# A change to a kernel

A Trainium2 kernel in raw Bass. Each change is traced through the code before it is run; then its result is given, and at the end why.

## The inputs

From the reference program:

~~~python
kernel_name = 'mk_adj_ffn_d2_adj_r2_f5fae4'
~~~

The reference program's inputs, by name, type and shape:

~~~text
x: float32 [1354, 256]
adj: float32 [1354, 1354]
L0_gnn_W: float32 [256]
L0_ffn_ln1_g: float32 [256]
L0_ffn_ln1_b: float32 [256]
L0_ffn_ln2_g: float32 [256]
L0_ffn_ln2_b: float32 [256]
L0_ffn_wq: float32 [256, 256]
L0_ffn_bq: float32 [256]
L0_ffn_wk: float32 [256, 256]
L0_ffn_bk: float32 [256]
L0_ffn_wv: float32 [256, 256]
L0_ffn_bv: float32 [256]
L0_ffn_wo: float32 [256, 256]
L0_ffn_bo: float32 [256]
L0_ffn_router_w: float32 [256, 8]
L0_ffn_router_b: float32 [8]
L0_ffn_w1: float32 [8, 256, 1024]
L0_ffn_b1: float32 [8, 1024]
L0_ffn_w2: float32 [8, 1024, 256]
L0_ffn_b2: float32 [8, 256]
L1_gnn_W: float32 [256, 256]
L1_gnn_attn_l: float32 [256, 1]
L1_gnn_attn_r: float32 [256, 1]
L1_ffn_Wg: float32 [256, 8]
L1_ffn_bg: float32 [8]
L1_ffn_W1: float32 [8, 256, 1024]
L1_ffn_b1: float32 [8, 1024]
L1_ffn_W2: float32 [8, 1024, 256]
L1_ffn_b2: float32 [8, 256]
~~~

## The kernel

This version passes the check below. Parts that the changes do not touch are left out, as marked.

~~~python
from contextlib import ExitStack
import numpy as np
import concourse.bass as bass
from concourse import mybir
F32 = mybir.dt.float32
F32R = mybir.dt.float32r
BF16 = mybir.dt.bfloat16
I32 = mybir.dt.int32
ALU = mybir.AluOpType
ACT = mybir.ActivationFunctionType
AX_X = mybir.AxisListType.X
P = 128
N = 1354
D = 256
DT = D // P
T = -(-N // P)
NP = T * P
LAST = N - (T - 1) * P
H = 8
DK = D // H
QC = 340
# ... lines 22 to 27 stand in the diff
CAP = int(np.ceil(N * 1.6 / E))
CAPP = CAP + CAP % 2
CT = -(-CAPP // P)
# ... lines 31 to 41 left out
SCALE = float(1.0 / np.sqrt(np.float32(DK)))
# ... lines 43 to 70 left out
def build_program(nc, a, out):
    with ExitStack() as ctx:
        base = -(-nc.sbuf_base // 32) * 32
        top = nc.sbuf_top
        cursor = [base]
        offsets = {}
        def place(name, shape, dtype=F32, parts=P):
            offsets[name] = cursor[0]
            size = int(np.prod(shape)) * (2 if dtype == BF16 else 4)
            t = nc.alloc_sbuf_tensor_at(name, [parts] + list(shape), dtype, offset=cursor[0])
            cursor[0] += -(-size // 32) * 32
            assert cursor[0] <= top, (name, cursor[0], top)
            return t
# ... lines 84 to 87 left out
        nat = place("nat", [T, D])
        nt = place("nt", [DT, NP])
        const = place("const", [C_END])
        ones = place("ones", [P])
# ... lines 92 to 94 left out
        rows = place("rows", [3, D])
# ... lines 96 to 132 left out
        zeros = place("zeros", [D])
        arena = cursor[0]
        assert arena + E * W1COLS * 4 <= top, (arena, top)
        w_l1 = place("w_l1", [E, W1COLS])
        half_l1 = arena + 4 * W1COLS * 4
        cursor[0] = arena
        adj0 = [place(f"adj0_{i}", [NP]) for i in range(3)]
# ... lines 140 to 156 stand in the diff
        cursor[0] = offsets["expo0"]
# ... lines 158 to 169 stand in the diff
        w_lo = [place(f"w_lo{i}", [B1AT], F32R) for i in range(2)]
        b_l0 = [place(f"b_l0_{i}", [FT + DT]) for i in range(2)]
        xs_t_all = place("xs_t_all", [DT, CAPP])
# ... lines 173 to 178 left out
        cursor[0] = offsets["nt"]
        h_hi = place("h_hi", [FT, CAPP], F32R)
        assert cursor[0] <= offsets["const"]
        cursor[0] = arena
# ... lines 183 to 197 left out
        assert cursor[0] <= half_l1
        cursor[0] = offsets["wgt0"]
        elu_exp = place("elu_exp", [GA * D])
        assert cursor[0] <= offsets["wgt_keep"]
        ident = const[:, C_ID:C_ID + P]
        valid = const[:, C_VALID:C_VALID + T]
# ... lines 204 to 209 stand in the diff
        y1t = place("y1t", [D])
        assert cursor[0] <= offsets["w_graph"]
        cursor[0] = offsets["nt"]
        h1pre = place("h1pre", [F])
        h1 = place("h1", [FT, P])
        assert cursor[0] <= offsets["const"]
        comb_t = lgt
        ps = ctx.enter_context(nc.psum_tensor("ps", [P, 8, 512], F32))
        def normed_dve(k, t=T - 1):
            return (k - 1) * ((T + 1) // 2) + t // 2 + 1
        def normed_act(k, t=T - 1):
            return (k - 1) * (T // 2) + (t + 1) // 2
# ... lines 222 to 229 stand in the diff
            return ctx.enter_context(nc.semaphore(name))
        s_x = [sem(f"x_loaded{n}") for n in range(len(X_PARTS))]
        s_x1 = sem("graph0_added")
# ... lines 233 to 255 left out
        s_v_ps = sem("v_product_done")
        s_vz = sem("v_pad_zeroed")
        s_v = sem("v_ready")
        s_v_st = [sem(f"v_stack_loaded{i}") for i in range(2)]
        s_stack = [sem(f"qk_stack_loaded{i}") for i in range(2)]
        s_kone = sem("k_ones_ready")
        s_s1 = sem("scores_for_max_done")
        s_mx = sem("chunk_max_ready")
        s_mq = sem("max_stats_step")
        s_hl = sem("neg_max_ready")
        s_mt = sem("neg_max_transposed")
        s_mrow = sem("neg_max_rows_ready")
        s_mload = [sem(f"neg_max_loaded{i}") for i in range(2)]
# ... lines 269 to 286 stand in the diff
        s_lgt = sem("router_rows_ready")
        s_lg_ps = sem("router_transposed")
        s_lg = sem("logits_ready")
# ... lines 290 to 304 left out
        s_hlo = sem("hidden_low_ready")
# ... lines 306 to 308 left out
        s_h0 = sem("h0_ready")
        s_y0_ps = sem("y0_product_done")
        s_yt = sem("y0_t_ready")
        s_yo_ps = sem("y0_transposed")
        s_yo = sem("y0_ready")
        s_ys = [sem(f"ys0_written{i}") for i in range(2)]
# ... lines 315 to 361 left out
        qk_chunks = [(hi_d, lo_d, mt, c) for hi_d, lo_d in ((q_hi_d, q_lo_d), (k_hi_d, k_lo_d))
                     for mt in range(DT) for c in range(QB)]
        w_l0_b2 = [b[:, FT:FT + DT] for b in b_l0]
        W1 = slice(0, DT * F)
# ... lines 366 to 394 stand in the diff
                sp.dma_start(x_res[:, lo:hi, :], a["x"][lo * P:hi * P, :].rearrange("(t p) d -> p t d", p=P)).then_inc(s_x[n], 16)
            sp.dma_start(const[:, :], a["const"]).then_inc(s_const, 16)
            sp.dma_start(rows[:, :, :].rearrange("p a d -> p (a d)"),
                         a["rows"].partition_broadcast(P)).then_inc(s_const, 16)
# ... lines 399 to 401 left out
            for name, dst in (("vecs", vecs[:, :]), ("w_attn", w_attn[:, :, :, :]), ("w_graph", w_graph[:, :, 0:D]),
                              ("w_graph_t", w_graph_t[:, :, :]), ("attn_lr", attn_lr[:, :, :]),
                              ("w_router", w_router[:, :, :, :]), ("b2_l1", b2_l1[:, :])):
                sp.dma_start(dst, a[name]).then_inc(s_wts, 16)
# ... lines 406 to 414 left out
            sp.dma_start(xs0_d.rearrange("(k p) d -> p k d", p=P),
                         zeros[:, None, :].to_broadcast([P, SLOTS0 // P, D])).then_inc(s_zfill, 16)
            sp.dma_start(xs1_d.rearrange("(k p) d -> p k d", p=P),
                         zeros[:, None, :].to_broadcast([P, TILES1, D])).then_inc(s_zfill, 16)
# ... lines 419 to 421 left out
            for n, (hi_d, lo_d, mt, c) in enumerate(qk_chunks):
                there = (slice(mt * P, mt * P + P), slice(c * NC4, c * NC4 + NC4))
# ... lines 424 to 429 left out
            def load_stack(k, h):
                for b, src in enumerate((q_hi_d, q_hi_d, q_lo_d)):
                    sp.dma_start(q_st[k].bitcast(F32)[b * DK:(b + 1) * DK, :],
                                 src[bass.ds(h * DK, DK), :]).then_inc(s_stack[k], 16)
                for b, src in enumerate((k_hi_d, k_lo_d, k_hi_d)):
# ... lines 435 to 443 stand in the diff
                             m_rows.bitcast(F32)[:, :]).then_inc(s_mload[k], 16)
            load_stack(0, 0)
            load_stack(1, 1)
            sp.wait_ge(s_v, T)
# ... lines 448 to 491 stand in the diff
                sp.dma_start(xs0[k][0:CREM, CT - 1, :],
                             xs0_d[bass.ds(e * CAPP + (CT - 1) * P, CREM), :]).then_inc(s_xs0[k], 16)
# ... lines 494 to 496 left out
            def experts(i, last):
                for k in range(2):
                    e = i * 2 + k
                    if not last:
                        sp.wait_ge(s_w1lo, e + 1)
                        sp.wait_ge(s_w2lo, e + 1)
                        sp.dma_start(w_l0[k][:, :], a["w_l0"][bass.ds(e + 2, 1), :, :]
# ... lines 504 to 506 left out
                    sp.wait_ge(s_yo, PRIMED + e + 1)
                    sp.dma_start(ys0_d[bass.ds(e * CAPP, (CT - 1) * P), :].rearrange("(c p) d -> p c d", p=P),
                                 y0[k][:, 0:CT - 1, :]).then_inc(s_ys[k], 16)
                    sp.dma_start(ys0_d[bass.ds(e * CAPP + (CT - 1) * P, CREM), :],
                                 y0[k][0:CREM, CT - 1, :]).then_inc(s_ys[k], 16)
# ... lines 512 to 514 left out
            sp.wait_ge(s_y0_ps, PRIMED + E)
# ... lines 516 to 533 left out
            def store_y1(t):
                sp.wait_ge(s_y1, PRIMED + t + 1)
                sp.dma_start(ys1_d[bass.ds(t * P, P), :], y1t[:, :]).then_inc(s_y1o, 16)
            with sp.Fori(0, TILES1 - 3) as t:
                store_y1(t)
                sp.wait_ge(s_x1_ps, t + 3)
                sp.dma_start(x1t[:, :], xs1_d[bass.ds(t * P + 3 * P, P), :]).then_inc(s_x1l, 16)
# ... lines 541 to 547 left out
            sp.dma_start(out[(T - 1) * P:N, :], x_res[0:LAST, T - 1, :]).then_inc(s_out, 16)
            sp.wait_ge(s_out, 4 * 16)
        @block.gpsimd
        def _(pool):
            for s in primed:
# ... lines 553 to 573 stand in the diff
                                   ALU.subtract).then_inc(s_w2lo, 1)
            second_low(0, 0)
# ... lines 576 to 579 left out
            for t in range(T):
                pool.indirect_dma_start(
                    out=xs0_d[:, :], out_offset=bass.IndirectOffsetOnAxis(ap=idx[:, 0, t:t + 1], axis=0),
                    in_=nat[:, t, :], in_offset=None, bounds_check=SLOTS0 - 1, oob_is_err=False).then_inc(s_scat, 16)
            pool.wait_ge(s_u2, T)
            pool.tensor_tensor(x_res[:, :, :], x_res[:, :, :], u[:, :, :], ALU.add).then_inc(s_x1u, 1)
            pool.wait_ge(s_scat, 16 * T)
            pool.memset(nat[:, :, :], 0.0).then_inc(s_gz, 1)
# ... lines 588 to 592 left out
            for k in range(2):
                pool.wait_ge(s_ys[k], PRIMED + 32 * (E // 2))
# ... lines 595 to 609 left out
            pool.memset(nat[:, :, :], 0.0).then_inc(s_gz, 1)
            pool.memset(u[:, :, :], 0.0).then_inc(s_gz, 1)
            pool.wait_ge(s_gz, 3)
            pool.wait_ge(s_y1o, PRIMED + 16 * TILES1)
# ... lines 614 to 620 left out
        def _(act):
# ... lines 622 to 624 left out
            def turned(r, g, b):
                for n in range(3):
                    lo, hi = 4 * n * P, min(4 * n + 4, T) * P
                    act.wait_ge(s_tr, 6 * r + 2 * n + 1)
                    if g is None:
                        act.activation(nt[:, 0, lo:hi], ps[:, 2 * n, 0:hi - lo], ACT.Identity).then_inc(s_tr_act, 1)
                    else:
                        act.activation(nt[:, 0, lo:hi], ps[:, 2 * n, 0:hi - lo], ACT.Identity,
                                       bias=vecs[:, b:b + 1], scale=vecs[:, g:g + 1]).then_inc(s_tr_act, 1)
            def normed(k, src, dst):
                act.wait_ge(s_rstd, k)
                for t in range(1, T, 2):
                    act.activation(dst[:, t, :], src[:, t, :], ACT.Identity, bias=shift[:, t:t + 1],
                                   scale=rstd[:, t:t + 1]).then_inc(s_norm_act, 1)
# ... lines 639 to 645 left out
            for n, (hi_d, lo_d, mt, c) in enumerate(qk_chunks):
# ... lines 647 to 650 left out
                pads = v == V_BK and c == QB - 1
                real = N - c * NC4 if pads else NC4
                last = act.activation(proj[n % 2][:, 0:real], ps[:, n % 8, 0:real], ACT.Identity,
                                      bias=vecs[:, v + mt:v + mt + 1])
                if pads:
                    last = act.activation(proj[n % 2][:, real:NC4], ps[:, (n - c) % 8, 0:NC4 - real], ACT.Identity,
                                          bias=vecs[:, v + mt:v + mt + 1])
                last.then_inc(s_qk_raw, 1)
# ... lines 659 to 682 stand in the diff
            turned(1, V_G2, V_B2)
            act.wait_ge(s_lg, 2)
            act.activation(probs[:, :, :], lg[:, :, :], ACT.Exp).then_inc(s_pexp, 1)
            def expert0(i, k, more):
                e = i * 2 + k
                act.wait_ge(s_w1lo, e + 1)
                for f in range(FT):
                    act.wait_ge(s_h0_ps, e * FT + (f + 1))
                    act.wait_ge(s_hlo, PRIMED + e * FT + max(f - 1, 0))
                    act.activation(h0[f % 2][:, :], ps[:, 2 + f % 2, 0:CAPP], ACT.Gelu,
                                   bias=b_l0[k][:, f:f + 1]).then_inc(s_h0, 1)
                if more:
                    act.wait_ge(s_y0_ps, PRIMED + e)
# ... lines 696 to 712 left out
            act.activation(fg[:, 1, :], agap[:, :], ACT.Exp, scale=0.2).then_inc(s_pqfg, 1)
# ... lines 714 to 718 left out
            def positive(j, k):
                act.activation(wgt[k][:, :], pq_rows[:, 0, :], ACT.Identity,
                               scale=fg[:, 0, bass.ds(j, 1)]).then_inc(s_t1, 1)
# ... lines 722 to 740 left out
            def gelu1(t):
# ... lines 742 to 744 left out
                for f in range(FT):
                    last = act.activation(h1[:, f, :], ps[:, 4 + f // 4, (f % 4) * P:(f % 4 + 1) * P],
# ... lines 747 to 751 left out
        def _(pe):
            def turn(r, k):
                for n in range(3):
                    pe.wait_ge(s_norm_dve, normed_dve(k, min(4 * n + 3, T - 1)))
                    pe.wait_ge(s_norm_act, normed_act(k, min(4 * n + 3, T - 1)))
                    for c in range(DT):
                        for t in range(4 * n, min(4 * n + 4, T)):
                            last = pe.transpose(ps[:, 2 * n + c, (t - 4 * n) * P:(t - 4 * n + 1) * P],
                                                nat[:, t, c * P:(c + 1) * P], ident)
                        last.then_inc(s_tr, 1)
# ... lines 762 to 782 left out
            for n, (hi_d, lo_d, mt, c) in enumerate(qk_chunks):
# ... lines 784 to 786 left out
                for kt in range(DT):
                    mm = pe.matmul(ps[:, n % 8, 0:NC4], w[:, kt, mt * P:(mt + 1) * P],
                                   nt[:, kt, c * NC4:(c + 1) * NC4], start=kt == 0, stop=kt == DT - 1)
                mm.then_inc(s_qk_ps, 1)
            for t in range(T):
                if t < 8:
                    pe.wait_ge(s_qk_raw, 8 + 4 * (t // 4) + 4)
                else:
                    pe.wait_ge(s_v, t - 7)
                for kt in range(DT):
# ... lines 797 to 807 stand in the diff
                pe.transpose(ps[0:2 * T, 0, 0:P], m_hl.bitcast(F32)[:, :], ident).then_inc(s_mt, 1)
            def scores(i, g, free=False):
                (k, m) = divmod(g % (2 * UNITS), UNITS)
                half, kt = divmod(m, T)
                if m == 0:
                    pe.wait_ge(s_mload[k], (i + g // (2 * UNITS)) * 16 + 16)
                if not free:
                    pe.wait_ge(s_exp, PRIMED + i * (2 * UNITS) + (g - 1))
                for c in range(2):
                    at = half * HALF + c * QC
# ... lines 818 to 882 stand in the diff
                    mm = pe.matmul(ps[:, t % 8, 0:D], nt[:, kt, t * P:(t + 1) * P], w_attn[:, 3, kt, :],
                                   start=kt == 0, stop=kt == DT - 1)
                mm.then_inc(s_wo, 1)
            def route(layer):
                for c in range(QB):
                    for kt in range(DT):
                        mm = pe.matmul(ps[0:E, 2 + c, 0:NC4], w_router[:, layer, kt, :],
                                       nt[:, kt, c * NC4:(c + 1) * NC4], start=kt == 0, stop=kt == DT - 1)
# ... lines 891 to 983 left out
            for n in range(3):
                w = (min(4 * n + 4, T) - 4 * n) * P
                for c in range(2):
                    at = c * T + 4 * n
# ... lines 988 to 1031 left out
            def up1(t):
# ... lines 1033 to 1035 left out
                for b in range(2):
                    for kt in range(DT):
                        at = kt * F + b * 512
# ... lines 1039 to 1048 left out
            def down1(t):
# ... lines 1050 to 1052 left out
                for f in range(FT):
                    at = DT * F + f * D
# ... lines 1055 to 1072 left out
        def _(dve):
            steps = [0]
            def step(ins):
                steps[0] += 1
                ins.then_inc(s_step, 1)
                dve.wait_ge(s_step, steps[0])
# ... lines 1079 to 1087 left out
            def moments():
                for t in range(T):
                    last = dve.bn_aggr(mv[:, t, :], stats[:, t, :])
# ... lines 1091 to 1094 left out
            def normed(src, dst, masked=False):
# ... lines 1096 to 1098 left out
                for t in range(0, T, 2):
                    last = apply(t, src, dst)
                    if masked and t == T - 1:
                        step(last)
                        last = dve.tensor_scalar(dst[:, t, :], dst[:, t, :], valid[:, t:t + 1], None, ALU.mult)
                    last.then_inc(s_norm_dve, 1)
            def turned(r, g, b):
                for n in range(3):
                    lo, hi = 4 * n * P, min(4 * n + 4, T) * P
                    dve.wait_ge(s_tr, 6 * r + 2 * n + 2)
                    src = ps[:, 2 * n + 1, 0:hi - lo]
                    if g is None:
                        dve.tensor_copy(nt[:, 1, lo:hi], src).then_inc(s_tr_dve, 1)
                    else:
                        dve.tensor_scalar(nt[:, 1, lo:hi], src, vecs[:, g + 1:g + 2], vecs[:, b + 1:b + 2],
                                          ALU.mult, ALU.add).then_inc(s_tr_dve, 1)
            for n, (lo, hi) in enumerate(X_PARTS):
                dve.wait_ge(s_x[n], 16)
                for t in range(lo, hi):
                    last = dve.bn_stats(stats[:, t, :], x_res[:, t, :])
# ... lines 1119 to 1121 left out
            for t in range(T):
                dve.wait_ge(s_norm_dve, normed_dve(1, t))
                dve.wait_ge(s_norm_act, normed_act(1, t))
                dve.tensor_tensor(nat[:, t, :], nat[:, t, :], rows[:, 2, :], ALU.mult).then_inc(s_hid, 1)
# ... lines 1126 to 1129 left out
            for b in range(6):
                w = min(2, T - 2 * b)
                dve.tensor_tensor(x_res[:, 2 * b:2 * b + w, :], x_res[:, 2 * b:2 * b + w, :],
                                  ps[:, b, 0:w * D].rearrange("p (t d) -> p t d", d=D), ALU.add).then_inc(s_x1, 1)
            for t in range(T):
                dve.wait_ge(s_x1, t // 2 + 1)
                last = dve.bn_stats(stats[:, t, :], x_res[:, t, :])
# ... lines 1137 to 1142 left out
            step(dve.tensor_tensor(rstd[:, :], shift[:, :], rstd_u[:, :], ALU.mult))
            minus_mean(rstd_u, shift_u)
            minus_mean(rstd, shift).then_inc(s_rstd, 1)
            for t in range(0, T, 2):
                apply(t, x_res, nat).then_inc(s_norm_dve, 1)
            dve.wait_ge(s_wts, WTS)
            turned(0, V_G1, V_B1)
            for n in range(len(qk_chunks)):
                dve.wait_ge(s_qk_raw, n + 1)
                if n >= 2:
                    dve.wait_ge(s_qk_out[n % 2], 32 * (n // 2))
                dve.tensor_copy(proj_hi[n % 2][:, :], proj[n % 2][:, :]).then_inc(s_qk_hi, 1)
# ... lines 1155 to 1173 stand in the diff
                dve.wait_ge(s_mq, h * 3 + 1)
                dve.tensor_scalar(negm[:, :], negm[:, :], -1.0, None, ALU.mult).then_inc(s_mq, 1)
                dve.wait_ge(s_mt, h)
                dve.wait_ge(s_mq, h * 3 + 2)
                dve.tensor_copy(m_hl[:, 0:T], negm[:, :]).then_inc(s_mq, 1)
# ... lines 1179 to 1232 stand in the diff
            turned(1, V_G2, V_B2)
            def over_e(v):
                return v[:, :, None].to_broadcast([P, T, E])
            def choose(layer):
                dve.wait_ge(s_lgt_ps, layer + 1)
                dve.tensor_scalar(lgt[:, :].rearrange("e (c n) -> e c n", c=QB), ps[0:E, 2:6, 0:NC4],
                                  vecs[0:E, V_RB + layer:V_RB + layer + 1], None, ALU.add).then_inc(s_lgt, 1)
# ... lines 1240 to 1242 left out
                step(dve.tensor_reduce(top1[:, :], lg[:, :, :], AX_X, ALU.max))
                step(dve.tensor_tensor(lg[:, :, :], lg[:, :, :], over_e(top1), ALU.subtract))
# ... lines 1245 to 1258 left out
            def row_number(dst, n):
                step(dve.tensor_scalar(skip[:, :], dst[:, :], 0.0, FAR, ALU.is_equal, ALU.mult))
                step(dve.tensor_tensor(skip[:, :], skip[:, :], dst[:, :], ALU.add))
                dve.tensor_scalar(idx[:, n, :], skip[:, :], -1.0, None, ALU.add).then_inc(s_idx, 1)
# ... lines 1263 to 1272 left out
            def xs_t(e):
                dve.wait_ge(s_xt_ps, e + 1)
                for c in range(DT):
                    last = dve.tensor_scalar(xs_t_all[:, c, :], ps[:, c, 0:CAPP], vecs[:, V_G2 + c:V_G2 + c + 1],
# ... lines 1277 to 1293 left out
            def expert0(i, k, first=False, more=True):
# ... lines 1295 to 1310 left out
                for c in range(DT):
                    last = dve.tensor_scalar(y0_t[:, c, :], ps[:, 4 + c, 0:CAPP], w_l0_b2[k][:, c:c + 1], None, ALU.add)
# ... lines 1313 to 1381 left out
            def elu(n, lo, hi):
# ... lines 1383 to 1390 left out
                for t in range(lo, hi):
                    last = dve.bn_stats(stats[:, t, :], x_res[:, t, :])
# ... lines 1393 to 1441 left out
            for n in range(3):
                lo, hi = 4 * n * P, min(4 * n + 4, T) * P
                last = dve.tensor_copy(comb_t[:, lo:hi], ps[0:E, n, 0:hi - lo])
# ... lines 1445 to 1483 left out
    one = [np.concatenate([_tiles(w1[e]).reshape(P, -1), _tiles(w2[e]).reshape(P, -1), _columns(b1[e])]
                          + ([_columns(b2[e])] if b2 is not None else []), axis=1) for e in range(E)]
# ... lines 1486 to 1495 left out
    for at, name in ((V_G1, "ln1_g"), (V_B1, "ln1_b"), (V_G2, "ln2_g"), (V_B2, "ln2_b"), (V_BQ, "bq"), (V_BK, "bk")):
# ... lines 1497 to 1520 left out
~~~

## The check

Each version is built for the chip and then run in the instruction-level simulator with its race detector on. The run must end, and the outputs must be finite and agree with the reference within bounds. A version can fail by a data race, a semaphore race, a deadlock, NaN or inf, wrong values, a read of memory that it has not written, or a refusal by the build. The simulator fills memory that was never written with NaN and refuses most reads of bytes that still belong to an earlier tile. The race detector takes semaphore waits and drains, with what follows from them, as order. Queue order serves between TensorE's matmuls and transposes, except in the row-tile case below; on another engine it does not order a compute instruction's write after an earlier compute instruction's read, whatever the distance. It also counts as data races, when nothing orders them, two engines on one PSUM bank and 32-partition quadrant, reads included; two matmuls from different row tiles of one tiling mode into one bank and quadrant; and two Pool instructions in which different Q7 cores both read or both write the same 16 partitions, the cores being counted from each operand's start partition. A wait on an engine's compute instruction covers its earlier compute instructions. Most reads of SBUF or PSUM bytes last written under another tensor's name are refused, padding included.

## Change 1, to the kernel above

~~~diff
--- before.py
+++ after.py
@@ -22,6 +22,8 @@
 QB = 4
 HALF = 2 * QC
 NC4 = NP // QB
+KB = 3
+KC = 452
 E = 8
 F = 1024
 FT = F // P
@@ -140,17 +142,15 @@
         cursor[0] = arena
         w_l0 = [place(f"w_l0_{i}", [WCOLS]) for i in range(2)]
         attn_at = cursor[0]
-        v_hi = place("v_hi", [T, D], F32R)
-        v_lo = place("v_lo", [T, D], F32R)
-        v_st = [place(f"v_st{i}", [T, 3 * DK], F32R) for i in range(2)]
+        v_all = place("v_all", [T, D])
+        v_st = [place(f"v_st{i}", [T, 2 * DK]) for i in range(2)]
         q_st = [place(f"q_st{i}", [NP], F32R) for i in range(2)]
         k_st = [place(f"k_st{i}", [NP], F32R) for i in range(2)]
         expo = [place(f"expo{i}", [HALF]) for i in range(4)]
-        expo_hi = [place(f"expo_hi{i}", [HALF], F32R) for i in range(4)]
-        expo_lo = [place(f"expo_lo{i}", [HALF], F32R) for i in range(4)]
-        ctx_raw = [place(f"ctx_raw{i}", [HALF], F32, 3 * DK) for i in range(2)]
-        den_all = place("den_all", [P], F32, H * T)
-        mx4 = place("mx4", [T, QB])
+        ctx_raw = [place(f"ctx_raw{i}", [HALF]) for i in range(2)]
+        den_even = place("den_even", [DT, 2 * HALF])
+        den_odd = place("den_odd", [DT, 2 * HALF])
+        mx4 = place("mx4", [T, KB])
         negm = place("negm", [T])
         m_hl = place("m_hl", [2 * T], F32R)
         m_rows = place("m_rows", [P], F32R, 2 * T)
@@ -158,12 +158,7 @@
         proj = [place(f"proj{i}", [NC4]) for i in range(2)]
         proj_hi = [place(f"proj_hi{i}", [NC4], F32R) for i in range(2)]
         proj_lo = [place(f"proj_lo{i}", [NC4], F32R) for i in range(2)]
-        v_tmp = [place(f"v_tmp{i}", [D]) for i in range(2)]
-        assert cursor[0] <= offsets["expo_lo0"]
-        cursor[0] = attn_at
-        den_rows = place("den_rows", [DT, NP])
-        ctx_low = place("ctx_low", [DT, NP])
-        assert cursor[0] <= offsets["expo0"]
+        assert cursor[0] <= offsets["ctx_raw0"]
         cursor[0] = attn_at
         xs0 = [place(f"xs0_{i}", [CT, D]) for i in range(2)]
         w_hi = [place(f"w_hi{i}", [B1AT], F32R) for i in range(2)]
@@ -204,6 +199,8 @@
         diag = nat[:, :, :].rearrange("p t d -> p (t d)").rearrange("p (k c) -> p k c", c=P)
         pq_rows = nt
         z = nat
+        ctx_even = nt
+        ctx_odd = nat[:, :, :].rearrange("p t d -> p (t d)").rearrange("p (c n) -> p c n", c=DT)
         cursor[0] = offsets["w_attn"]
         x1t = place("x1t", [D])
         x1t_t = place("x1t_t", [DT, P])
@@ -222,8 +219,6 @@
         def scratch(name, shape):
             return nc.dram_tensor(name, shape, F32, kind="Internal").ap()
         q_hi_d, q_lo_d, k_hi_d, k_lo_d = (scratch(n, [D, NP]) for n in ("q_hi_d", "q_lo_d", "k_hi_d", "k_lo_d"))
-        ctx_hi_d, ctx_lo_d = scratch("ctx_hi_d", [D, NP]), scratch("ctx_lo_d", [D, NP])
-        den_d, inv_d = scratch("den_d", [H, NP]), scratch("inv_d", [H, NP])
         xs0_d, ys0_d = scratch("xs0_d", [SLOTS0, D]), scratch("ys0_d", [SLOTS0, D])
         xs1_d, ys1_d = scratch("xs1_d", [SLOTS1, D]), scratch("ys1_d", [SLOTS1, D])
         def sem(name):
@@ -269,18 +264,11 @@
         s_s2 = sem("scores_done")
         s_exp = sem("exp_ready")
         s_av = sem("attn_product_done")
-        s_lo = [sem("exp_low_by_pool"), sem("exp_low_by_dve")]
-        s_cr = sem("ctx_copied")
-        s_cout = [sem(f"ctx_half_written{i}") for i in range(2)]
-        s_cpad = sem("ctx_pad_written")
-        s_den = sem("denominators_loaded")
-        s_inv = sem("inverse_ready")
-        s_invd = sem("inverse_written")
-        s_cin = sem("ctx_loaded")
-        s_inv_in = sem("inverse_denominators_loaded")
+        s_cr = [sem("first_half_copied"), sem("second_half_copied")]
+        s_cout = [sem(f"ctx_half_placed{i}") for i in range(2)]
+        s_pad = sem("ctx_pad_cleared")
+        s_cn = sem("ctx_norm_step")
         s_ctx = sem("ctx_normed")
-        s_vt = sem("v_biased")
-        s_vhi = sem("v_high_ready")
         s_wo = sem("out_product_done")
         s_u2 = sem("u2_ready")
         s_lgt_ps = sem("router_product_done")
@@ -366,29 +354,17 @@
         W2 = slice(DT * F, B1AT)
         hg_flat = u_or_h[:, 0:T * D]
         UNITS = 2 * T
-        CHUNKS = T * QB
+        CHUNKS = T * KB
         WTS = 16 * 7
         PRIMED = 1
-        primed = [s_exp, *s_lo, s_av, s_cr, *s_cout, s_h0, s_hlo, s_y0_ps, s_yt, s_yo_ps, s_yo, *s_ys,
+        primed = [s_exp, s_av, *s_cr, *s_cout, s_h0, s_hlo, s_y0_ps, s_yt, s_yo_ps, s_yo, *s_ys,
                   s_g1, s_y1_ps, s_y1, s_y1o]
         block = ctx.enter_context(nc.Block())
-        beside = {m: 3 if m % 2 else 2 for m in range(17)} | {17: 2}
-        MT_AT = 18
-        assert sum(beside.values()) == T * QB
+        GROUPS = [[half * T + kt for kt in pair] for half in range(2)
+                  for pair in ((0, 1), (2, 3), (4, 5), (6, 7), (8, 9), (10,))]
+        MT_AT = 17
+        FILL = (0, 1, 6, 7)
         YT_AT = 3
-        LAG = 1
-        by_dve = [m in (6, 12, 19, 21) for m in range(UNITS)]
-        def low_count(g):
-            k, m = divmod(g, UNITS)
-            return by_dve[m], k * by_dve.count(by_dve[m]) + by_dve[:m + 1].count(by_dve[m])
-        def lows_taken(i, who):
-            return i * (2 * by_dve.count(who))
-        def take_low(engine, i, g):
-            before = i * (2 * UNITS) + g
-            engine.wait_ge(s_exp, PRIMED + before + 1)
-            engine.wait_ge(s_av, PRIMED + (before - 3 if g > 2 else i * (2 * UNITS)))
-            engine.tensor_tensor(expo_lo[g % 4][:, :], expo[g % 4][:, :], expo_hi[g % 4].bitcast(F32)[:, :],
-                                 ALU.subtract).then_inc(s_lo[low_count(g)[0]], 1)
         @block.sync
         def _(sp):
             for n, (lo, hi) in enumerate(X_PARTS):
@@ -435,9 +411,7 @@
                     sp.dma_start(k_st[k].bitcast(F32)[b * DK:(b + 1) * DK, :],
                                  src[bass.ds(h * DK, DK), :]).then_inc(s_stack[k], 16)
             def load_values(k, h):
-                for b, src in enumerate((v_hi, v_lo)):
-                    sp.dma_start(v_st[k].bitcast(F32)[:, :, b * DK:(b + 1) * DK],
-                                 src.bitcast(F32)[:, :, bass.ds(h * DK, DK)]).then_inc(s_v_st[k], 16)
+                sp.dma_start(v_st[k][:, :, 0:DK], v_all[:, :, h * DK:(h + 1) * DK]).then_inc(s_v_st[k], 16)
             def load_max(k, h):
                 sp.wait_ge(s_mrow, h + 1)
                 sp.dma_start(q_st[k].bitcast(F32)[3 * DK:3 * DK + 2, :].rearrange("c (t p) -> c t p", p=P),
@@ -448,44 +422,26 @@
             load_values(0, 0)
             load_values(1, 1)
             load_max(0, 0)
-            for part_d in (ctx_hi_d, ctx_lo_d):
-                sp.dma_start(part_d[:, 2 * HALF:NP].rearrange("(c p) n -> p c n", p=P),
-                             zeros[:, 0:DT * (NP - 2 * HALF)].rearrange("p (c n) -> p c n", c=DT)).then_inc(s_cpad, 16)
-            sp.dma_start(den_d[:, 2 * HALF:NP], ones[0:H, 0:NP - 2 * HALF]).then_inc(s_cpad, 16)
             def store_half(h, half):
-                sp.wait_ge(s_cr, PRIMED + h * 2 + (half + 1))
+                rows_at = slice((h % 4) * DK, (h % 4 + 1) * DK)
                 cols = slice(half * HALF, (half + 1) * HALF)
-                sp.dma_start(den_d[bass.ds(h, 1), cols], ctx_raw[half][2 * DK:2 * DK + 1, :]).then_inc(s_cout[half], 16)
-                for b, part_d in enumerate((ctx_hi_d, ctx_lo_d)):
-                    sp.dma_start(part_d[bass.ds(h * DK, DK), cols],
+                if h == 0:
+                    sp.wait_ge(s_pad, 1)
+                sp.wait_ge(s_cr[half], PRIMED + h + 1)
+                for b, dst in enumerate((ctx_even, den_even, ctx_odd, den_odd)):
+                    sp.dma_start(dst[rows_at, h // 4, cols],
                                  ctx_raw[half][b * DK:(b + 1) * DK, :]).then_inc(s_cout[half], 16)
-            def heads(i, last):
-                for k in range(2):
-                    h = i * 2 + k
-                    store_half(h, 0)
-                    if not (last and k):
-                        load_max(1 - k, h + 1)
-                    if not last:
-                        sp.wait_ge(s_s2, h * UNITS + UNITS)
-                        load_stack(k, h + 2)
-                    store_half(h, 1)
-                    if not last:
-                        load_values(k, h + 2)
-            with sp.Fori(0, H // 2 - 1) as i:
-                heads(i, False)
-            heads(H // 2 - 1, True)
-            for half in range(2):
-                sp.wait_ge(s_cout[half], PRIMED + 48 * H)
-            sp.wait_ge(s_cpad, 48)
-            sp.dma_start(den_all[:, :], den_d.rearrange("h (t p) -> (h t) p", p=P)).then_inc(s_den, 16)
-            sp.dma_start(nt[:, :, :], ctx_hi_d.rearrange("(c p) n -> p c n", p=P)).then_inc(s_cin, 16)
-            sp.dma_start(ctx_low[:, :, :], ctx_lo_d.rearrange("(c p) n -> p c n", p=P)).then_inc(s_cin, 16)
-            sp.wait_ge(s_inv, 1)
-            sp.dma_start(inv_d.rearrange("h (t p) -> (h t) p", p=P), den_all[:, :]).then_inc(s_invd, 16)
-            sp.wait_ge(s_invd, 16)
-            for c in range(DT):
-                sp.dma_start(den_rows[:, c, :], inv_d[c * (H // DT):(c + 1) * (H // DT), None, :]
-                             .to_broadcast([H // DT, DK, NP])).then_inc(s_inv_in, 16)
+            for h in range(H):
+                k = h % 2
+                store_half(h, 0)
+                if h + 1 < H:
+                    load_max(1 - k, h + 1)
+                if h + 2 < H:
+                    sp.wait_ge(s_s2, h * UNITS + UNITS)
+                    load_stack(k, h + 2)
+                store_half(h, 1)
+                if h + 2 < H:
+                    load_values(k, h + 2)
             def load_xs0(k, e):
                 sp.dma_start(xs0[k][:, 0:CT - 1, :], xs0_d[bass.ds(e * CAPP, (CT - 1) * P), :]
                              .rearrange("(c p) d -> p c d", p=P)).then_inc(s_xs0[k], 16)
@@ -553,21 +509,18 @@
                 pool.sem_inc(s, PRIMED)
             pool.memset(zeros[:, :], 0.0).then_inc(s_zero, 1)
             pool.memset(ones[:, :], 1.0).then_inc(s_ones, 1)
-            for v in (v_hi, v_lo):
-                pool.memset(v.bitcast(F32)[:, T - 1, :], 0.0).then_inc(s_vz, 1)
+            pool.memset(v_all[:, T - 1, :], 0.0).then_inc(s_vz, 1)
             for k in range(2):
-                pool.memset(v_st[k].bitcast(F32)[:, 0:T - 1, 2 * DK:3 * DK], 1.0).then_inc(s_vz, 1)
-                pool.memset(v_st[k].bitcast(F32)[:, T - 1, 2 * DK:3 * DK], 0.0).then_inc(s_vz, 1)
-            pool.wait_ge(s_vz, 6)
+                pool.memset(v_st[k][:, 0:T - 1, DK:2 * DK], 1.0).then_inc(s_vz, 1)
+                pool.memset(v_st[k][:, T - 1, DK:2 * DK], 0.0).then_inc(s_vz, 1)
+            pool.wait_ge(s_vz, 5)
             for k in range(2):
-                pool.memset(v_st[k].bitcast(F32)[0:LAST, T - 1, 2 * DK:3 * DK], 1.0).then_inc(s_vz, 1)
+                pool.memset(v_st[k][0:LAST, T - 1, DK:2 * DK], 1.0).then_inc(s_vz, 1)
                 pool.memset(k_st[k].bitcast(F32)[3 * DK:3 * DK + 2, :], 1.0).then_inc(s_kone, 1)
-            pool.wait_ge(s_vz, 8)
+            pool.wait_ge(s_vz, 7)
             pool.wait_ge(s_kone, 2)
-            with pool.Fori(0, H // 2) as i:
-                for g in range(2 * UNITS):
-                    if not low_count(g)[0]:
-                        take_low(pool, i, g)
+            pool.wait_ge(s_v_ps, T)
+            pool.memset(ctx_even[:, :, 2 * HALF:NP], 0.0).then_inc(s_pad, 1)
             def second_low(e, k):
                 pool.wait_ge(s_whi, e * 2 + 2)
                 pool.tensor_tensor(w_lo[k][:, W2], w_l0[k][:, W2], w_hi[k].bitcast(F32)[:, W2],
@@ -659,24 +612,28 @@
             def exps(i, g):
                 before = i * (2 * UNITS) + g
                 act.wait_ge(s_s2, before + 1)
-                who, n = low_count(g - 4) if g >= 4 else (by_dve[UNITS - 4 + g], 0)
-                act.wait_ge(s_lo[who], PRIMED + lows_taken(i, who) + n)
                 act.wait_ge(s_av, PRIMED + (before - 3 if g > 2 else i * (2 * UNITS)))
-                src = ps[:, 2 + 2 * (g % 2):4 + 2 * (g % 2), 0:QC]
-                act.activation(expo[g % 4][:, :].rearrange("p (c q) -> p c q", c=2), src, ACT.Exp, scale=SCALE)
-                act.activation(expo_hi[g % 4][:, :].rearrange("p (c q) -> p c q", c=2), src, ACT.Exp,
-                               scale=SCALE).then_inc(s_exp, 1)
+                act.activation(expo[g % 4][:, :].rearrange("p (c q) -> p c q", c=2),
+                               ps[:, 2 + 2 * (g % 2):4 + 2 * (g % 2), 0:QC], ACT.Exp, scale=SCALE).then_inc(s_exp, 1)
+            def copy_first(i, k):
+                h = i * 2 + k
+                act.wait_ge(s_av, PRIMED + h * UNITS + T)
+                act.wait_ge(s_cout[0], PRIMED + h * 64)
+                act.activation(ctx_raw[0][:, :].rearrange("p (c q) -> p c q", c=2), ps[:, 6:8, 0:QC],
+                               ACT.Identity).then_inc(s_cr[0], 1)
             for t in range(T):
                 act.activation(u[:, t, :], x_res[:, t, :], ACT.Identity, bias=shift_u[:, t:t + 1],
                                scale=rstd_u[:, t:t + 1]).then_inc(s_u1, 1)
             with act.Fori(0, H // 2) as i:
                 for g in range(2 * UNITS):
                     exps(i, g)
+                    if g % UNITS == T + 1:
+                        copy_first(i, g // UNITS)
             def weights_high(k, loaded):
                 act.wait_ge(s_w0[k], loaded)
                 for w in (W1, W2):
                     act.activation(w_hi[k][:, w], w_l0[k][:, w], ACT.Identity).then_inc(s_whi, 1)
-            act.wait_ge(s_ctx, 1)
+            act.wait_ge(s_ctx, 4)
             weights_high(0, 16)
             root(4)
             normed(3, u, nat)
@@ -797,11 +754,11 @@
                     mm = pe.matmul(ps[:, t % 8, 0:D], nt[:, kt, t * P:(t + 1) * P], w_attn[:, 2, kt, :],
                                    start=kt == 0, stop=kt == DT - 1)
                 mm.then_inc(s_v_ps, 1)
-            def max_chunk(h, k, n, free):
-                if free:
-                    pe.wait_ge(s_mx, h * CHUNKS + (n - 1))
-                pe.matmul(ps[:, n % 2, 0:QC], q_st[k][0:3 * DK, (n // QB) * P:(n // QB + 1) * P],
-                          k_st[k][0:3 * DK, (n % QB) * QC:(n % QB + 1) * QC],
+            def max_chunk(h, k, n, bank, behind):
+                if n >= behind:
+                    pe.wait_ge(s_mx, h * CHUNKS + (n - behind + 1))
+                pe.matmul(ps[:, bank, 0:KC], q_st[k][0:3 * DK, (n // KB) * P:(n // KB + 1) * P],
+                          k_st[k][0:3 * DK, (n % KB) * KC:(n % KB + 1) * KC],
                           start=True, stop=True).then_inc(s_s1, 1)
             def max_rows(h):
                 pe.wait_ge(s_hl, h + 1)
@@ -818,65 +775,61 @@
                     mm = pe.matmul(ps[:, 2 + 2 * (g % 2) + c, 0:QC], k_st[k][0:3 * DK + 2, kt * P:(kt + 1) * P],
                                    q_st[k][0:3 * DK + 2, at:at + QC], start=True, stop=True)
                 mm.then_inc(s_s2, 1)
-            def values(k, m, c, e, first, last):
-                return pe.matmul(ps[0:3 * DK, 6 + c, 0:QC], v_st[k][:, m % T, :], e[:, c * QC:(c + 1) * QC],
-                                 start=first and m % T == 0, stop=last and m % T == T - 1)
-            def low_values(i, g):
+            def values(i, g, c):
                 k, m = divmod(g, UNITS)
-                who, n = low_count(g)
-                pe.wait_ge(s_lo[who], PRIMED + lows_taken(i, who) + n)
-                for c in range(2):
-                    mm = values(k, m, c, expo_lo[g % 4], False, True)
-                mm.then_inc(s_av, 1)
+                kt = m % T
+                at = 2 * DK * (kt % 2)
+                return pe.matmul(ps[at:at + 2 * DK, 6 + c, 0:QC], v_st[k][:, kt, :], expo[g % 4][:, c * QC:(c + 1) * QC],
+                                 start=kt < 2, stop=kt >= T - 2)
             def heads(i, last):
-                for g in range(2 * UNITS):
-                    k, m = divmod(g, UNITS)
+                for k in range(2):
                     h = i * 2 + k
                     more = not (last and k)
-                    done = sum(beside.get(j, 0) for j in range(m))
-                    chunks = list(range(done, done + beside.get(m, 0))) if more else []
-                    if m == 0 and more:
+                    chunks = list(range(CHUNKS)) if more else []
+                    def chunk():
+                        if chunks:
+                            n = chunks.pop(0)
+                            max_chunk(h + 1, 1 - k, n, n % 2, 2)
+                    if more:
                         pe.wait_ge(s_stack[1 - k], i * 96 + (96 if k == 0 else 192))
                         pe.wait_ge(s_mrow, h + 1)
-                    if m == 0:
-                        pe.wait_ge(s_v_st[k], i * 32 + 32)
-                    def chunk():
-                        if chunks:
-                            max_chunk(h + 1, 1 - k, chunks.pop(0), True)
-                    def ahead():
-                        if not (last and g + 2 >= 2 * UNITS):
-                            scores(i, g + 2)
-                    if more and m == MT_AT:
-                        max_rows(h + 1)
-                    ahead()
-                    chunk()
-                    if m % T == 0:
+                    pe.wait_ge(s_v_st[k], i * 16 + 16)
+                    for group in GROUPS:
+                        if more and group[0] == MT_AT:
+                            max_rows(h + 1)
+                        for m in group:
+                            g = k * UNITS + m
+                            if not (last and g + 2 >= 2 * UNITS):
+                                scores(i, g + 2)
+                            chunk()
+                        if group[0] == 0:
+                            pe.wait_ge(s_cr[1], PRIMED + h)
+                        if group[0] == T:
+                            pe.wait_ge(s_cr[0], PRIMED + h + 1)
+                        pe.wait_ge(s_exp, PRIMED + h * UNITS + (group[-1] + 1))
+                        for m in group:
+                            values(i, k * UNITS + m, 0)
                         chunk()
-                        pe.wait_ge(s_cr, PRIMED + h * 2 + m // T)
-                    pe.wait_ge(s_exp, PRIMED + h * UNITS + (m + 1))
-                    for c in range(2):
-                        values(k, m, c, expo_hi[g % 4], True, False)
-                    chunk()
-                    if m % T >= LAG:
-                        low_values(i, g - LAG)
-                    chunk()
-                    if m % T == T - 1:
-                        for back in range(LAG - 1, -1, -1):
-                            low_values(i, g - back)
+                        for m in group:
+                            values(i, k * UNITS + m, 1).then_inc(s_av, 1)
+                        if len(group) > 1:
+                            chunk()
             pe.wait_ge(s_v, T)
             pe.wait_ge(s_kone, 2)
-            pe.wait_ge(s_vz, 8)
+            pe.wait_ge(s_vz, 7)
             pe.wait_ge(s_stack[0], 96)
             for n in range(CHUNKS):
-                max_chunk(0, 0, n, n >= 2)
+                max_chunk(0, 0, n, FILL[n % 4], 4)
             max_rows(0)
             scores(0, 0, free=True)
             scores(0, 1, free=True)
             with pe.Fori(0, H // 2 - 1) as i:
                 heads(i, False)
             heads(H // 2 - 1, True)
-            pe.wait_ge(s_ctx, 1)
-            for t in range(T):
+            pe.wait_ge(s_ctx, 3)
+            for t in range(T):
+                if t * P + P > HALF:
+                    pe.wait_ge(s_ctx, 4)
                 if t >= 8:
                     pe.wait_ge(s_u2, t - 7)
                 for kt in range(DT):
@@ -1155,19 +1108,14 @@
                 dve.wait_ge(s_qk_hi, n + 1)
                 dve.tensor_tensor(proj_lo[n % 2][:, :], proj[n % 2][:, :], proj_hi[n % 2].bitcast(F32)[:, :],
                                   ALU.subtract).then_inc(s_qk_lo, 1)
-            dve.wait_ge(s_vz, 2)
+            dve.wait_ge(s_vz, 1)
             for t in range(T):
                 w = P if t < T - 1 else LAST
                 dve.wait_ge(s_v_ps, t + 1)
-                dve.tensor_tensor(v_tmp[t % 2][0:w, :], ps[0:w, t % 8, 0:D], rows[0:w, 0, :], ALU.add).then_inc(s_vt, 1)
-                dve.wait_ge(s_vt, t + 1)
-                dve.tensor_copy(v_hi[0:w, t, :], v_tmp[t % 2][0:w, :]).then_inc(s_vhi, 1)
-                dve.wait_ge(s_vhi, t + 1)
-                dve.tensor_tensor(v_lo[0:w, t, :], v_tmp[t % 2][0:w, :], v_hi.bitcast(F32)[0:w, t, :],
-                                  ALU.subtract).then_inc(s_v, 1)
-            def chunk_max(h, n):
+                dve.tensor_tensor(v_all[0:w, t, :], ps[0:w, t % 8, 0:D], rows[0:w, 0, :], ALU.add).then_inc(s_v, 1)
+            def chunk_max(h, n, bank):
                 dve.wait_ge(s_s1, h * CHUNKS + (n + 1))
-                dve.tensor_reduce(mx4[:, n // QB, n % QB:n % QB + 1], ps[:, n % 2, 0:QC], AX_X, ALU.max).then_inc(s_mx, 1)
+                dve.tensor_reduce(mx4[:, n // KB, n % KB:n % KB + 1], ps[:, bank, 0:KC], AX_X, ALU.max).then_inc(s_mx, 1)
             def neg_max(h):
                 dve.wait_ge(s_mx, (h + 1) * CHUNKS)
                 dve.tensor_reduce(negm[:, :], mx4[:, :, :], AX_X, ALU.max).then_inc(s_mq, 1)
@@ -1179,54 +1127,61 @@
                 dve.wait_ge(s_mq, h * 3 + 3)
                 dve.tensor_tensor(m_hl[:, T:2 * T], negm[:, :], m_hl.bitcast(F32)[:, 0:T],
                                   ALU.subtract).then_inc(s_hl, 1)
-            def copy_half(h, half):
-                dve.wait_ge(s_av, PRIMED + h * UNITS + T * (half + 1))
-                dve.wait_ge(s_cout[half], PRIMED + h * 48)
-                dve.tensor_copy(ctx_raw[half][:, :].rearrange("p (c q) -> p c q", c=2),
-                                ps[0:3 * DK, 6:8, 0:QC]).then_inc(s_cr, 1)
-            def head(i, k, more):
+            def copy_second(h):
+                dve.wait_ge(s_av, PRIMED + h * UNITS + UNITS)
+                dve.wait_ge(s_cout[1], PRIMED + h * 64)
+                dve.tensor_copy(ctx_raw[1][:, :].rearrange("p (c q) -> p c q", c=2),
+                                ps[:, 6:8, 0:QC]).then_inc(s_cr[1], 1)
+            def next_max(i, k):
                 h = i * 2 + k
-                n = 0
-                for m in range(UNITS):
-                    if m == T:
-                        copy_half(h, 0)
-                    if by_dve[m]:
-                        take_low(dve, i, k * UNITS + m)
-                    if more:
-                        for _ in range(beside.get(m, 0)):
-                            chunk_max(h + 1, n)
-                            n += 1
-                            if n == CHUNKS:
-                                neg_max(h + 1)
-                    if more and m == MT_AT:
-                        dve.wait_ge(s_mt, h + 2)
-                        dve.wait_ge(s_mload[k], i * 16 + 16)
-                        dve.tensor_copy(m_rows[:, :], ps[0:2 * T, 0, 0:P]).then_inc(s_mrow, 1)
-                copy_half(h, 1)
+                for n in range(CHUNKS):
+                    chunk_max(h + 1, n, n % 2)
+                neg_max(h + 1)
+                dve.wait_ge(s_mt, h + 2)
+                dve.wait_ge(s_mload[k], i * 16 + 16)
+                dve.tensor_copy(m_rows[:, :], ps[0:2 * T, 0, 0:P]).then_inc(s_mrow, 1)
+            norms = [0]
+            def normalize(c, cols, placed):
+                def then(ins):
+                    norms[0] += 1
+                    ins.then_inc(s_cn, 1)
+                    dve.wait_ge(s_cn, norms[0])
+                for half, n in placed:
+                    dve.wait_ge(s_cout[half], PRIMED + 64 * n)
+                then(dve.tensor_tensor(den_even[:, c, cols], den_even[:, c, cols], den_odd[:, c, cols], ALU.add))
+                dve.tensor_tensor(ctx_even[:, c, cols], ctx_even[:, c, cols], ctx_odd[:, c, cols], ALU.add)
+                then(dve.reciprocal(den_even[:, c, cols], den_even[:, c, cols]))
+                dve.tensor_tensor(ctx_even[:, c, cols], ctx_even[:, c, cols], den_even[:, c, cols],
+                                  ALU.mult).then_inc(s_ctx, 1)
             for n in range(CHUNKS):
-                chunk_max(0, n)
+                chunk_max(0, n, FILL[n % 4])
             neg_max(0)
             dve.wait_ge(s_mt, 1)
             dve.tensor_copy(m_rows[:, :], ps[0:2 * T, 0, 0:P]).then_inc(s_mrow, 1)
             dve.wait_ge(s_u1, T)
             step(dve.tensor_tensor(u[:, :, :], u[:, :, :], rows[:, 1:2, :].to_broadcast([P, T, D]), ALU.add))
             with dve.Fori(0, H // 2 - 1) as i:
-                head(i, 0, True)
-                head(i, 1, True)
-            head(H // 2 - 1, 0, True)
-            head(H // 2 - 1, 1, False)
-            dve.wait_ge(s_den, 16)
-            dve.reciprocal(den_all[:, :], den_all[:, :]).then_inc(s_inv, 1)
-            dve.wait_ge(s_cin, 32)
-            step(dve.tensor_tensor(nt[:, :, :], nt[:, :, :], ctx_low[:, :, :], ALU.add))
-            dve.wait_ge(s_inv_in, 16 * DT)
-            dve.tensor_tensor(nt[:, :, :], nt[:, :, :], den_rows[:, :, :], ALU.mult).then_inc(s_ctx, 1)
-            for t in range(T):
+                for k in range(2):
+                    next_max(i, k)
+                    copy_second(i * 2 + k)
+            next_max(H // 2 - 1, 0)
+            copy_second(H - 2)
+            first, second = slice(0, HALF), slice(HALF, 2 * HALF)
+            normalize(0, first, ((0, 4),))
+            normalize(0, second, ((1, 4),))
+            normalize(1, first, ((0, H),))
+            copy_second(H - 1)
+            def add_out(t):
                 dve.wait_ge(s_wo, t + 1)
                 dve.tensor_tensor(u[:, t, :], u[:, t, :], ps[:, t % 8, 0:D], ALU.add).then_inc(s_u2, 1)
                 if t >= 1:
                     dve.wait_ge(s_u2, t)
                     dve.bn_stats(stats[:, t - 1, :], u[:, t - 1, :])
+            for t in range(3):
+                add_out(t)
+            normalize(1, second, ((1, H),))
+            for t in range(3, T):
+                add_out(t)
             dve.wait_ge(s_u2, T)
             step(dve.bn_stats(stats[:, T - 1, :], u[:, T - 1, :]))
             normed(u, nat)
~~~

### Trace

1. Inventory, in diff order.
- KB=3, KC=452. Arena: v_all, narrower v_st, plain F32 expo, 128-partition ctx_raw, den_even/den_odd; expo_hi/lo, den_rows, ctx_low and v_tmp go.
- ctx_even is nt; ctx_odd is a view of nat. DRAM ctx/den scratch goes.
- Semaphores: s_cr per half, s_cout by 64 per head, s_pad, s_cn, s_ctx up to 4.
- GROUPS, MT_AT=17, FILL=(0,1,6,7).
- SP: one value load, four SBUF placements per half, unrolled heads.
- Pool: s_vz 5/7, low loop gone, pad memset.
- ACT: one exp per unit, copy_first.
- PE: chunks of 452, column-split values, paired groups, early out product.
- DVE: direct v_all, copy_second, normalize, add_out.

2. Constants: T=11, NP=1408, LAST=74, HALF=680, UNITS=22, CHUNKS=33. Chunk columns end at 3*452=1356, inside 1408; 452 fp32 fit a 512-word bank. Columns 1354 and 1355 are pads, which the `if pads` branch fills from earlier keys' bank, so the maximum stays finite.

3. Space, from attn_at: v_all 11264, v_st to 16896, q_st to 28160, k_st to 39424, expo to 50304, ctx_raw to 55744, den_even to 66624, den_odd to 77504. The old set passed 91000, so it shrinks. proj through proj_lo take 8448 against expo's 10880, so the new assert holds. The early Pool memsets move down; do they touch adj0? adj0 is 16896 B from arena, and two w_l0 of at least 16384 B each come before attn_at. They do not.

4. Do later tenants collide with the moved buffers? w_hi covers 6144..38912 and w_lo reaches 71680, over den_even and den_odd. ACT writes w_hi only after `act.wait_ge(s_ctx, 4)`; `second_low` waits on s_whi. The fourth s_ctx follows s_cout[1] >= 513, which covers the last ctx_raw reads. b_l0 at 71680 lies over den_odd; its first load or copy is left out. It lay over expo_hi before, so it already had to come after attention. The xs0 load's wait is left out too, but its source is scattered from the later nat.

5. Pool counts: 1+4=5, then 2 more=7. v_all's memset is the first s_vz increment, and DVE waits for 1 before rewriting rows 0:74. Rows 74..127 remain zero. The LAST ones follow the wait for 5. PE waits 7.

6. Are nt and nat free when head 0 is placed? Pool waits `s_v_ps, T`, then memsets nt columns 1360:1408 and raises s_pad; SP waits for it at h=0. V products are PE's last nt reads, and PE's transposes of nat come before them. DVE and ACT turned nt earlier, ordered through PE. Writes and reads use the same tensor names.

7. Values: kt even writes partitions 0:64, odd 64:128, of banks 6 and 7. start holds for kt 0 and 1. The Trainium skill's PSUM page says that first_mm clears bits only on the quadrants written, so kt=1 clears quadrants 2 and 3 and leaves kt=0's sum. stop falls at 9 and 10. Output start 64 is a legal column tile; operands are F32 on both sides, M=64, K=128. Bands of 32 are context even, denominator even, context odd, denominator odd, as `enumerate((ctx_even, den_even, ctx_odd, den_odd))` expects.

8. Exp slots: exp g writes slot g%4 after s_av >= 1+before-3, meaning unit g-4 is complete; each c=1 matmul increments. Can pairing deadlock? Group (0,1) issues scores 2 and 3, needing exp 0 and 1. Group (4,5) needs exp 4 and 5, hence units 0 and 1, complete. Group 10 issues score 12, needing exp 10 and unit 6. At a pass end, group 43 issues score 45 after exp 43; next-pass exp 0 needs all 44 units, then complete. Progress holds.

9. Half copies: ACT runs copy_first after exp 12. PE in group (11,12) issues scores 13 and 14, needing exp 11 and 12, then waits s_cr[0]. exp 12 needs unit 8; copy_first needs 11 units. No cycle. copy_second is waited for by `s_cr[1], PRIMED + h` before the next head's unit 0. Those waits also separate the readers from PE in banks 6/7.

10. Chunks: pairs pop 4, the single 2. First half 22, then 26, 30, 33: all popped before group 17, where max_rows waits s_hl. Chunk n>=2 waits for chunk n-2 on bank n%2; chunks 0 and 1 follow s_mrow >= h+1, after the bank 0 copy. Initial fill: chunk n waits for n-4, and s_v >= 11 frees all banks. Values enter 6/7 after max_rows(0), hence after every fill read.

11. SP at head h: store first half, load_max after s_mrow h+2, load_stack after s_s2, second half, load_values. The s_cr[1] wait implies head h's values are complete, so v_st[k] is free. PE expects 16*(i+1). The s_cout waits 1+64h take full totals; next-head DMAs come only after a copy that passed the same wait, so later increments cannot stand in.

12. DVE end: after copy_second(6), normalize waits 257, 257, then 513 on s_cout[0]. The last needs head 7's first half, from ACT, with no DVE help, since PE's chunk list is empty and s_cr[1]=8 is met. Then copy_second(7). Inside normalize, the s_cn waits order the denominator add before reciprocal and both before the multiply; the unsignalled ctx add is earlier than the waited reciprocal.

13. Out product: t=4 ends at column 640, under 680, for both kt, covered by s_ctx 3. t=5 waits for 4, which follows add_out(2), needing only s_wo 3. No cycle. t=6,7 use banks 6/7 after s_ctx 4, behind copy_second(7). t=8 waits s_u2 1. Banks 2 to 5 were read by exps, already waited for. Columns 1360:1408 are Pool's zeros, reached through s_pad, SP, s_cout, s_ctx.

14. Could normed(3) overwrite ctx_odd early? ACT passed s_ctx 4, and DVE itself waited s_cn after those reads. Ordered.

15. Weighing: no printed line gives a race, stall or unwritten read. The riskiest new access is placing heads into nt and nat during attention; `pool.wait_ge(s_v_ps, T)` with `sp.wait_ge(s_pad, 1)` closes it. What remains is the unseen b_l0 fill and placement asserts. The forecast is a pass.

Verdict before the run: it passes the check (chance of passing: 85 in 100).

### Result

The version passed the check.

## Why change 1 passed

A near version failed with a data race:

~~~text
RaceCondition: Serialization hazard (Pool instruction with Q7 core 0 writing SBUF partitions 96-111 then Pool instruction with Q7 core 6 writing SBUF partitions 96-111): the earlier instruction is Pool instruction #15 and engine Pool is only synchronized with Pool instructions through #11 when the current instruction issues; two Q7 cores both reading, or both writing, the same 16 SBUF partitions at the same time can corrupt data and hang the Pool engine (seen on trn2 hardware). Make the Pool engine wait for the earlier instruction's completion before it issues the current one.
Earlier instruction:
[cut]
~~~

From that version to this one:

~~~diff
--- before.py
+++ after.py
@@ -518,4 +518,6 @@
                 pool.memset(v_st[k][0:LAST, T - 1, DK:2 * DK], 1.0).then_inc(s_vz, 1)
                 pool.memset(k_st[k].bitcast(F32)[3 * DK:3 * DK + 2, :], 1.0).then_inc(s_kone, 1)
+            pool.wait_ge(s_vz, 7)
+            pool.wait_ge(s_kone, 2)
             pool.wait_ge(s_v_ps, T)
             pool.memset(ctx_even[:, :, 2 * HALF:NP], 0.0).then_inc(s_pad, 1)
~~~

The easiest place to break is the added Pool `memset(ctx_even[:, :, 2 * HALF:NP], 0.0)`. It starts at partition 0, so Q7 core 6 writes partitions 96-111. Shortly before it, the same queue runs `pool.memset(k_st[k].bitcast(F32)[3 * DK:3 * DK + 2, :], 1.0)`. That operand starts at partition 96, so core 0 writes partitions 96 and 97. The two tensors hold different bytes, but different cores write one 16-partition group.

The rule comes from the checker's statement and the message. The Trainium skill's GPSIMD page adds that consecutive Pool instructions are no barrier between Q7 cores.

`pool.wait_ge(s_kone, 2)` keeps it right: both k_st fills are complete before the ctx_even memset issues. `pool.wait_ge(s_vz, 7)` covers the v_st fills beside them.

The near version lacks exactly these two lines. `pool.wait_ge(s_v_ps, T)` stood there too and did not help, because the V products say nothing about the k_st fills. The last earlier wait is `pool.wait_ge(s_vz, 5)`, and four memsets follow it. That fits the message: synchronized through #11, hazard with #15. So #15 is likely the second k_st fill, and the later instruction the ctx_even memset.

On a chip. No chip run of this version is shown, and a pass in the simulator leaves that open.

The trace in hindsight. The forecast was right, but its reasons miss the nearest risk. Step 5 recounts the s_vz waits, and step 6 asks whether nt is free. Neither asks which Q7 cores write partitions 96-111 in the k_st fills and in the pad memset, and s_kone is never mentioned. Step 15 credits `pool.wait_ge(s_v_ps, T)` with `sp.wait_ge(s_pad, 1)`; those order the pad against nt's earlier readers and the placements, not the Pool pair, and the near version failed with the Pool wait in place.

Recounted: 33 chunks, 77504 bytes, 22/26/30/33 pops, 257 and 513. Steps 4 and 15 leave the b_l0 and xs0 waits and the placement asserts to left-out lines; the pass settles these for the simulator and build only.

To carry over. When a full-height Pool memset is added after a Pool write that starts at a nonzero partition, map each to Q7 cores from its own start partition. If different cores write the same 16 partitions, look for a Pool wait on the earlier instruction or on a later Pool compute instruction issued before the second write, or for a Pool drain between the two, even when the tensors differ.
